# A change to a kernel

A Trainium2 kernel in raw Bass. Each change is traced through the code before it is run; then its result is given, and at the end why.

## The inputs

From the reference program:

~~~python
kernel_name = 'mk_adaln_ffn_d2_seqx_r8_23f270'
~~~

The reference program's inputs, by name, type and shape:

~~~text
x: float32 [2, 512, 128]
cond_1024: float32 [2, 128]
mask_Bx1x1xS_ff0: float32 [2, 1, 1, 512]
L0_cond_c_attn_w: float32 [128, 384]
L0_cond_c_attn_b: float32 [384]
L0_cond_c_proj_w: float32 [128, 128]
L0_cond_c_proj_b: float32 [128]
L0_cond_uk_w: float32 [128, 128]
L0_cond_uk_b: float32 [128]
L0_cond_uv_w: float32 [128, 128]
L0_cond_uv_b: float32 [128]
L0_ffn_expert_tokens: float32 [8, 128]
L0_ffn_W1: float32 [8, 128, 512]
L0_ffn_b1: float32 [8, 512]
L0_ffn_W2: float32 [8, 512, 512]
L0_ffn_b2: float32 [8, 512]
L0_ffn_W3: float32 [8, 512, 128]
L0_ffn_b3: float32 [8, 128]
L1_cond_weight: float32 [1, 128, 128, 1]
L1_ffn_gate_w: float32 [128, 8]
L1_ffn_c_fc: float32 [8, 128, 512]
L1_ffn_fc_bias: float32 [8, 1, 512]
L1_ffn_c_proj: float32 [8, 512, 128]
L1_ffn_proj_bias: float32 [8, 1, 128]
~~~

## The kernel

This version passes the check below. Parts that the changes do not touch are left out, as marked.

~~~python
from contextlib import ExitStack
import concourse.bass as bass
from concourse import mybir
ALU = mybir.AluOpType
ACT = mybir.ActivationFunctionType
F32 = mybir.dt.float32
BF16 = mybir.dt.bfloat16
F16 = mybir.dt.float16
I32 = mybir.dt.int32
U32 = mybir.dt.uint32
AX_X = mybir.AxisListType.X
P = 128
B, S, D = 2, 512, 128
R = S // P
H, HD = 16, 8
# ... lines 16 to 18 left out
E = 8
HID = 512
HC = HID // P
# ... lines 22 to 29 left out
IMG = 32
SLOTS0 = B * S
NB = (2 * B * S + E * (P - 1)) // P
CAP = int(1.25 * B * S * 2 / E)
CT = -(-CAP // P)
LAST = CAP - (CT - 1) * P
CLEAR_ROWS = 16
N_CLEAR = E * SLOTS0 // P // CLEAR_ROWS + 2
IN_UP = 16.0
W_UP = 128.0
DOWN = 1.0 / (IN_UP * W_UP)
PRODUCTS = ((0, 0), (0, 1), (1, 0))
W_TILES = HC * HC + 2 * HC
W_EARLY = HC * HC + HC
W_RING = 4
LEAD, UNROLL = 3, 4
# ... lines 46 to 51 stand in the diff
N_ROWS = ROW_IMG + B
def score_units():
    out = []
    for kc in range(KC):
        heads = 1 if kc < 2 else kc if kc == 2 else 4
# ... lines 57 to 63 left out
def build(nc, x, cond, mask, attn_w, attn_b, proj_w, proj_b, uk_w, uk_b, uv_w, uv_b,
          et, W1, b1, W2, b2, W3, b3, l1w, gate_w, c_fc, fc_b, c_proj, pr_b, out):
    ctx = ExitStack()
    with ctx:
# ... lines 68 to 74 left out
        x0_d = dram("x0_slots", (E * SLOTS0, 2 * D + 2), F16)
        x1_d = dram("x1_slots", (DUMP1 + P, D + 1), F32)
        y0_d = dram("y0_rows", (FREE1, D), F32)
        y1_d = dram("y1_rows", (FREE1 + E * CT * P, D), F32)
        def sb(name, shape, dt=F32, stack=ctx):
            return stack.enter_context(nc.sbuf_tensor(name, shape, dt))
        w2_sb = [[sb(f"w2_sb{k}{q}", [P, E * HID], F16) for q in range(2)] for k in range(HC)]
        zeros = w2_sb[HC - 1][0]
        w1_sb = [[sb(f"w1_sb{m}{q}", [P, E * P], F16) for q in range(2)] for m in range(HC)]
        w_ring = [sb(f"w_ring{n}", [P, E, P]) for n in range(W_RING)]
        x_sb = sb("x_sb", [P, B, R, D])
        sent = sb("sent", [P, B, 2, R, D + 1])
        ident = sb("ident", [P, P])
        identh = sb("identh", [P, P], F16)
# ... lines 89 to 102 left out
        free_row = sb("free_row", [P, E, CT])
        is_free = sb("is_free", [P, CT])
        top_v = sb("top_v", [P, B, R, 8])
        top_i = sb("top_i", [P, B, R, 8], U32)
        top_f = sb("top_f", [P, B, R, 8])
        oh = sb("oh", [P, 2, B, R, E])
        ohsum = sb("ohsum", [P, B, R, E])
# ... lines 110 to 112 left out
        pick = sb("pick", [P, 2, B, R, E])
        slot_f = sb("slot_f", [P, 2, B, R])
        rank_f = sb("rank_f", [P, 2, B, R])
        keep = sb("keep", [P, 2, B, R])
        slot0 = sb("slot0", [P, 2, B, R], I32)
        slot1 = sb("slot1", [P, 2, B, R], I32)
# ... lines 119 to 124 stand in the diff
        ended = sb("ended", [1, NB, E])
        endblk = sb("endblk", [1, NB, E])
        tabf = sb("tabf", [1, 5, NB])
        tab = sb("tab", [1, 2, NB], I32)
        with ExitStack() as at:
            with ExitStack() as pre:
# ... lines 131 to 135 left out
                part = sb("part", [P, 2 * B, 3, IMG + S], BF16, pre)
# ... lines 137 to 174 left out
        w3_sb = [[sb(f"w3_sb{k}{q}", [P, E * P], F16) for q in range(2)] for k in range(HC)]
        b3_sb = sb("b3_sb", [P, E * D])
        fc_sb = sb("fc_sb", [P, E, HID])
        cp_sb = sb("cp_sb", [P, E, HC, D])
        prb_sb = sb("prb_sb", [P, E, D])
        back = sb("back", [P, 2, B, R, D])
        id_all = sb("id_all", [P, NB], I32)
        id_now = sb("id_now", [P, 2], I32)
        id1 = sb("id1", [P, 4, CT], I32)
        xcT = sb("xcT", [P, B, R, P])
        with ExitStack() as f0:
            xg = sb("xg", [P, 2, 2 * D + 2], F16, f0)
            xgT = sb("xgT", [P, 2, 2, P], F16, f0)
            h32 = sb("h32", [P, 2, HID], F32, f0)
            z32 = sb("z32", [P, HID], F32, f0)
            h1 = sb("h1", [P, 2, 2, HID], F16, f0)
            h2 = sb("h2", [P, 2, 2, HID], F16, f0)
            y_sb = sb("y_sb", [P, 2, D], F32, f0)
        tg = sb("tg", [P, 2, CT, D + 1])
        tgT = sb("tgT", [P, 2, 2, CAP], F16)
# ... lines 195 to 200 stand in the diff
        (x_in, rows_in, wqkv_in, uk_in, cond_in, mask_in, misc_in, b3_in, w_hi, w_lo, l1w_in,
         zero_out) = sems(
            "x_in rows_in wqkv_in uk_in cond_in mask_in misc_in b3_in w_hi w_lo l1w_in "
            "zero_out")
        w_in = [sem(f"w_in{n}") for n in range(W_RING)]
        pool_step, dve_step, act_step, ident_ready, consts, zeroed = sems(
            "pool_step dve_step act_step ident_ready consts zeroed")
        (xT_done, xT_ready, cols_done, cols_ready, img_done, img_ready, qkv_done, qkv_ready, hi_ready,
         mid_ready, parts_ready, v_done, v_ready, simg_done, simg_ready, vimg_done, vimg_ready,
         var_ready, sqrt_ready, wc_ready, wcT_done, wcT_ready, mask_ready, kbd_ready, vplace_ready) = sems(
# ... lines 211 to 215 left out
        a_done, a_used, m_parts, s_done, exp_done, pv_done, o_ready, cnt_ready, slot_ready, tab_ready = sems(
# ... lines 217 to 219 left out
        sent0, tx_done, xgT_ready, mm1_done, gelu1_done, h1_ready, mm2_done, gelu2_done, h2_ready, \
            mm3_done, y_ready = sems(
                "sent0 tx_done xgT_ready mm1_done gelu1_done h1_ready mm2_done gelu2_done h2_ready "
                "mm3_done y_ready")
        hi1_ready, hi2_ready, z_copied, tz_done = sems("hi1_ready hi2_ready z_copied tz_done")
        xg_in = [sem(f"xg_in{n}") for n in range(2)]
        y_out = [sem(f"y_out{n}") for n in range(2)]
        back_in = [sem(f"back_in{n}") for n in range(B)]
        x1_ready, xc_done, xc_ready, xcT_done, xcT_ready, lg_done, cnt1_ready, rank1_done, slot1_ready, dl_ready, \
            th_ready, sent1 = sems(
# ... lines 230 to 235 stand in the diff
        z_out = [sem(f"z_out{n}") for n in range(2)]
        back1_in = [sem(f"back1_in{n}") for n in range(B)]
        def stepper(eng, stepped):
            steps = 0
            def step(ins):
                nonlocal steps
                steps += 1
                ins.then_inc(stepped, 1)
                eng.wait_ge(stepped, steps)
# ... lines 245 to 253 left out
        def chunk_units(kc):
            return [k + 1 for k, u in enumerate(UNITS) if u[0] == kc]
        def b_pieces():
            out = [[] for _ in range(groups + 1)]
            for c in range(groups * KC + 1):
                n, kc = divmod(c, KC)
# ... lines 260 to 262 left out
                if c:
                    out[n] += [("pv", *divmod(c - 1, KC))]
# ... lines 265 to 270 left out
        def merged(one, two):
            at = sorted([(i / len(one), 0, p) for i, p in enumerate(one)]
                        + [((i + 0.5) / len(two), 1, p) for i, p in enumerate(two)], key=lambda q: q[:2])
# ... lines 274 to 283 left out
        a_at = {p: i for i, p in enumerate(a_order)}
        pair = [ctx.enter_context(nc.psum_tensor(f"pair{n}", [P, 2, 512], F32)) for n in range(2)]
        single = [ctx.enter_context(nc.psum_tensor(f"bank{n}", [P, 512], F32)) for n in range(4, 8)]
        def bank(n):
            return pair[n // 2][:, n % 2, :] if n < 4 else single[n - 4][:, :]
        FC_BANKS = (2, 3, 6, 7)
        XC_BANKS = ((0, 1), (4, 5))
# ... lines 291 to 296 left out
        def chunk_of(w):
            n, k = divmod(w, NU)
# ... lines 299 to 309 left out
        def w_tile(n):
            cols_of = lambda c: slice(c * P, (c + 1) * P)
            by_expert = lambda t, at: t[:, :].rearrange("p (e n) -> p e n", e=E)[:, :, at]
            if n < HC * HC:
                k, m = divmod(n, HC)
                return W2[:, cols_of(k), cols_of(m)], [by_expert(t, cols_of(m)) for t in w2_sb[k]]
            k = (n - HC * HC) % HC
# ... lines 317 to 324 left out
        def _(sp):
# ... lines 326 to 337 left out
            def store_parts(b):
                for i in range(2):
# ... lines 340 to 343 left out
                    for c, m in enumerate(which):
                        sp.dma_start(rows[c * HD:(c + 1) * HD].rearrange("d h t -> h d t"),
                                     part[:, n, m, 0:width]).then_inc(rows_out[n], 16)
# ... lines 347 to 364 left out
            def load_a(n):
                b, g = divmod(n, NG)
# ... lines 367 to 371 left out
            def load_b(n):
                b, g = divmod(n, NG)
# ... lines 374 to 416 left out
                    load_block(j, LEAD + n, first[n])
            first = table(mybir.EngineType.SP, 1, REST, NB - REST)
            for i in range(REST, NB):
                load_block(0, i, first[i - REST])
# ... lines 421 to 437 stand in the diff
            for b in range(B):
                sp.wait_ge(r_ready, R * (b + 1))
                sp.dma_start(out[b].rearrange("(p r) d -> p r d", r=R), x_sb[:, b]).then_inc(out_sent, 16)
            sp.wait_ge(out_sent, 16 * B)
        @block.gpsimd
        def _(pool):
            step = stepper(pool, pool_step)
            step(pool.memset(ident[:, :], 0.0))
            pool.affine_select(out=ident[:, :], in_=ident[:, :], compare_op=ALU.not_equal, fill=1.0, base=0,
                               pattern=[[-1, P]], channel_multiplier=1).then_inc(ident_ready, 1)
# ... lines 448 to 453 left out
            pool.affine_select(out=identb[:, :], in_=identb[:, :], compare_op=ALU.not_equal, fill=1.0,
                               base=0, pattern=[[-1, P]], channel_multiplier=1)
            pool.affine_select(out=identh[:, :], in_=identh[:, :], compare_op=ALU.not_equal, fill=1.0,
                               base=0, pattern=[[-1, P]], channel_multiplier=1)
            pool.affine_select(out=causal_a[:, :], in_=causal_a[:, :], compare_op=ALU.is_ge, fill=MASKED,
                               base=0, pattern=[[-1, P]], channel_multiplier=1)
            pool.affine_select(out=causal_b[:, :], in_=causal_b[:, :], compare_op=ALU.is_ge, fill=MASKED,
                               base=0, pattern=[[1, P]], channel_multiplier=-1)
            pool.affine_select(out=tri[:, :], in_=tri[:, :], compare_op=ALU.is_ge, fill=0.0, base=-1,
                               pattern=[[1, P]], channel_multiplier=-1)
            pool.memset(mrowone[:, :, 1:IMG], 0.0)
            step(pool.affine_select(out=hmask[:, :], in_=hmask[:, :], compare_op=ALU.is_ge, fill=0.0,
                                    base=0, pattern=[[-HD, H]], channel_multiplier=1))
            step(pool.affine_select(out=hmask[:, :], in_=hmask[:, :], compare_op=ALU.is_ge, fill=0.0,
                                    base=HD - 1, pattern=[[HD, H]], channel_multiplier=-1))
            pool.tensor_copy(hsel[:, :, 0], hmask[:, :])
            pool.affine_select(out=place[:, :, 0:HD], in_=place[:, :, 0:HD], compare_op=ALU.not_equal,
                               fill=1.0, base=0, pattern=[[-HD, H], [-1, HD]], channel_multiplier=1)
            at_one = onec[:, :, HD].rearrange("p (g j) -> p g j", j=G)
# ... lines 473 to 478 stand in the diff
            pool.iota(bidx[:, :, :], [[1, NB], [0, E]], base=0, channel_multiplier=0, **any_f)
            for b in range(B):
                for k in range(2):
                    pool.iota(sent[:, b, k].bitcast(I32)[:, :, D], [[1, R]], base=1 + (k * B + b) * S,
                              channel_multiplier=R)
            pool.iota(free_row[:, :, :], [[CT * P, E], [P, CT]], base=FREE1, channel_multiplier=1, **any_f)
            pool.iota(dump[:, :], [[0, 1]], base=DUMP1, channel_multiplier=1, **any_f).then_inc(consts, 1)
# ... lines 486 to 495 left out
            x1_clear = x1_d[0:DUMP1].rearrange("(p w) d -> p w d", p=P)
# ... lines 497 to 506 left out
            def dispatch(b, k, slots, dst, signal):
                for r in range(R):
                    row = sent[:, b, k, r, :]
                    pool.indirect_dma_start(
                        dst, bass.IndirectOffsetOnAxis(ap=slots[:, k, b, r:r + 1], axis=0),
                        row.bitcast(F16) if dst is x0_d else row, None).then_inc(signal, 16)
# ... lines 513 to 519 left out
            for i in range(NB):
                if i < E // 2:
                    two = slice(2 * i, 2 * i + 2)
                    pool.dma_start(fc_sb[:, two, :], c_fc[two].rearrange("e p n -> p e n")).then_inc(l1w_in, 16)
                    pool.dma_start(cp_sb[:, two], c_proj[two].rearrange("e (c p) n -> p e c n", p=P)
                                   ).then_inc(l1w_in, 16)
                if i == E // 2:
                    pool.dma_start(prb_sb[:, :, :].rearrange("p e d -> p (e d)"),
                                   pr_b.rearrange("e o d -> (e o d)").partition_broadcast(P)
                                   ).then_inc(l1w_in, 16)
                if i:
                    pool.wait_ge(y_out[(i - 1) % 2], 16 * ((i - 1) // 2 + 1))
                pool.wait_ge(y_ready, i + 1)
                pool.indirect_dma_start(
                    y0_d, bass.IndirectOffsetOnAxis(ap=id_now[:, i % 2:i % 2 + 1], axis=0),
                    y_sb[:, i % 2, :], None).then_inc(y_out[i % 2], 16)
# ... lines 536 to 545 stand in the diff
                        y1_d, bass.IndirectOffsetOnAxis(ap=id1[0:k, e % 4, c:c + 1], axis=0),
                        z_sb[0:k, e % 2, c, :], None).then_inc(z_out[e % 2], 16)
        @block.scalar
        def _(act):
            act.dma_start(wqkv[:, :], attn_w).then_inc(wqkv_in, 16)
# ... lines 551 to 561 left out
            for n in range(2 * B):
                b, i = divmod(n, 2)
# ... lines 564 to 566 left out
                act.copy(part[:, n, 0, 0:w], src).then_inc(hi_ready, 1)
                act.wait_ge(mid_ready, n + 1)
                act.copy(part[:, n, 1, 0:w], res[:, i, 0:w]).then_inc(act_step, 1)
            def high_part(n):
                act.wait_ge(w_in[n % W_RING], 16 * (n // W_RING + 1))
                if n == (HC - 1) * HC:
                    act.wait_ge(zero_out, 16 * N_CLEAR)
                act.activation(w_tile(n)[1][0], w_ring[n % W_RING][:, :, :], ACT.Copy, scale=W_UP
# ... lines 575 to 602 left out
            def hidden_units(i, e, got, to, bias_row, done):
                for c in range(HC):
                    ins = act.activation(to[:, c * P:(c + 1) * P], got[:, c * P:(c + 1) * P], ACT.Gelu,
                                         bias=cols[:, bass.ds(e * HC + (bias_row + c), 1)], scale=DOWN)
# ... lines 607 to 630 left out
                for n in range(UNROLL):
                    gelu1(j, LEAD + n + 2, of[n + 2])
                    gelu2(j, LEAD + n, of[n])
            of = table(mybir.EngineType.Activation, 0, REST, NB - REST)
            for i in range(REST, NB):
# ... lines 636 to 651 stand in the diff
                    if e and c % 2 == 0:
                        act.wait_ge(hT_ready, 2 * e - 1 + c // 2)
                    act.activation(h1_32[:, c, :], bank(FC_BANKS[c])[:, 0:CAP], ACT.Gelu,
                                   bias=cols[:, ROW_FC + e * HC + c:ROW_FC + e * HC + c + 1], scale=DOWN
                                   ).then_inc(hid_done, 1)
                    if c % 2:
                        act.wait_ge(hid_done, e * HC + c + 1)
                        if e >= 2:
                            act.wait_ge(z_done, e - 1)
                        act.activation(hT[:, e % 2, 0, c - 1:c + 1, :], h1_32[:, c - 1:c + 1, :], ACT.Copy,
                                       scale=IN_UP).then_inc(hT_hi, 1)
        @block.tensor
        def _(pe):
            mm, tr = pe.matmul, pe.transpose
# ... lines 666 to 678 left out
            mm(bank(4), wqkv[:, 0:D], xT[:, 0, :], start=True, stop=True).then_inc(qkv_done, 1)
            mm(bank(5), wqkv[:, D:2 * D], xT[:, 0, :], start=True, stop=True).then_inc(qkv_done, 1)
            pe.wait_ge(cols_ready, 1)
            mm(bank(3)[:, 0:B], ukT, cols[:, ROW_IMG:ROW_IMG + B], start=True, stop=True)
            mm(bank(3)[:, B:2 * B], uvT, cols[:, ROW_IMG:ROW_IMG + B], start=True, stop=True
               ).then_inc(img_done, 1)
            pe.wait_ge(xT_ready, 2)
            mm(bank(6), wqkv[:, 0:D], xT[:, 1, :], start=True, stop=True).then_inc(qkv_done, 1)
            mm(bank(7), wqkv[:, D:2 * D], xT[:, 1, :], start=True, stop=True).then_inc(qkv_done, 1)
            for b in range(B):
                for kc in range(KC):
                    ins = mm(bank(b)[:, kc * P:(kc + 1) * P], xT[:, b, kc * P:(kc + 1) * P],
# ... lines 691 to 693 left out
            for b in range(B):
                pe.wait_ge(vplace_ready, b + 1)
                for g in range(NG):
                    ins = mm(bank(3)[:, g * P:(g + 1) * P],
# ... lines 698 to 702 left out
            for b in range(B):
                pe.wait_ge(qkv_ready, 2 * b + 1)
                for t in range(KC):
                    at_c = (b * KC + t) * H
                    ins = mm(bank(2)[:, at_c:at_c + H], q32[:, b, t * P:(t + 1) * P], kimg_bd[:, b, :],
# ... lines 708 to 718 left out
            def score(n, t, hp):
                b, g = divmod(n, NG)
                pe.wait_ge(qka_in[n % 2], 32 * (n // 2 + 1))
                n_keys = (t + 1) * P
                for i in range(2):
                    j = 2 * hp + i
                    to = a_bank(("score", n, t, hp))[:, i, :]
                    mm(to[:, 0:n_keys], qa[:, n % 2, j, t * P:(t + 1) * P],
                       ka[:, n % 2, j, IMG:IMG + n_keys], start=True, stop=False)
                    ins = mm(to[:, t * P:n_keys], identb[:, :], causal_a[:, :], start=False, stop=True)
                return ins
            def second_scores(n, k):
                v = s_index(n, k)
                to = bank(4 + v % 3)
# ... lines 733 to 767 left out
            for piece in schedule:
# ... lines 769 to 777 left out
                to = a_bank(piece)[:, 0, :]
                if kind == "score":
                    ins = score(*arg)
                elif kind == "maxT":
                    pe.wait_ge(m_parts, arg[0] + 1)
                    to = to.bitcast(BF16)
# ... lines 784 to 821 left out
            def transpose_x(j, c):
# ... lines 823 to 826 left out
                to = bank(0).bitcast(F16)
# ... lines 828 to 840 left out
            def second_layer(j, c, e):
# ... lines 842 to 845 left out
                for k in range(HC):
                    for n, (wq, hq) in enumerate(PRODUCTS):
                        ins = mm(bank(3), h1[:, s, hq, k * P:(k + 1) * P], w2_sb[k][wq][:, bass.ds(e * HID, HID)],
                                 start=(k == 0 and n == 0), stop=(k == HC - 1 and n == len(PRODUCTS) - 1))
                ins.then_inc(mm2_done, 1)
            def transpose_z(j, c):
# ... lines 852 to 855 left out
                for m in range(HC):
                    ins = tr(bank(4)[:, m * P:(m + 1) * P], z32[:, m * P:(m + 1) * P], ident[:, :])
                ins.then_inc(tz_done, 1)
            def third_layer(j, c, e):
# ... lines 860 to 863 left out
                for k in range(HC):
                    for n, (wq, hq) in enumerate(PRODUCTS):
                        ins = mm(bank(5)[:, 0:D], h2[:, s, hq, k * P:(k + 1) * P],
                                 w3_sb[k][wq][:, bass.ds(e * P, P)], start=(k == 0 and n == 0),
                                 stop=(k == HC - 1 and n == len(PRODUCTS) - 1))
# ... lines 869 to 905 left out
            def logits(b):
                pe.wait_ge(xcT_ready, b + 1)
                for r in range(R):
                    ins = mm(bank(2 + b)[:, r * E:(r + 1) * E], xcT[:, b, r, :], gate_sb[:, :], start=True,
                             stop=True)
                ins.then_inc(lg_done, 1)
            for b in range(B):
                for r in range(R):
                    pe.wait_ge(x1_ready, b * R + r + 1)
                    ins = mm(bank(XC_BANKS[b][1])[:, r * D:(r + 1) * D], x_sb[:, b, r, :], wcT_sb[:, b, :],
                             start=True, stop=True)
                ins.then_inc(xcT_done, 1)
                for r in range(R):
                    ins = mm(bank(XC_BANKS[b][0])[:, r * D:(r + 1) * D], wcT_sb[:, b, :], x_sb[:, b, r, :],
                             start=True, stop=True)
                ins.then_inc(xc_done, 1)
                logits(b)
            c1 = cntb[:, :, :, :].rearrange("p k b e -> p (k b) e")
            for n in range(2 * B):
                if n < 2:
                    pe.wait_ge(cnt1_ready, n + 1)
                to = bank(6 if n == 0 else 7)[:, n * E:(n + 1) * E]
                ins = mm(to, tri[:, :], c1[:, n, :], start=True, stop=(n == 0))
                for before in range(n):
# ... lines 930 to 944 stand in the diff
                    if e:
                        pe.wait_ge(hid_done, n - HC + 1)
                    for i, (wq, xq) in enumerate(PRODUCTS):
                        ins = mm(bank(FC_BANKS[c])[:, 0:CAP], fc16[wq][:, e, c * P:(c + 1) * P],
                                 tgT[:, e % 2, xq, :], start=(i == 0), stop=(i == len(PRODUCTS) - 1))
                    ins.then_inc(fc_done, 1)
            def project(e):
                pe.wait_ge(hT_ready, (e + 1) * 2)
                if e >= 2:
                    pe.wait_ge(z_ready, e - 1)
                for t in range(CT):
                    k = P if t < CT - 1 else LAST
                    for c in range(HC):
                        for i, (wq, hq) in enumerate(PRODUCTS):
                            ins = mm(bank(4 + e % 2)[0:k, t * P:t * P + D],
# ... lines 960 to 970 stand in the diff
                    hidden(e + 1)
                project(e)
        @block.vector
        def _(dve):
            step = stepper(dve, dve_step)
            tt, ts, copy = dve.tensor_tensor, dve.tensor_scalar, dve.tensor_copy
# ... lines 977 to 979 left out
            for b in range(B):
                step(dve.scalar_tensor_tensor(out=wc_sb[:, b, :], in0=lw_sb, scalar=float(D) ** -0.5,
                                              in1=cond_bc[:, b, :], op0=ALU.mult, op1=ALU.mult))
                step(dve.tensor_tensor_reduce(out=sq_sb, in0=wc_sb[:, b, :], in1=wc_sb[:, b, :], scale=1.0,
                                              scalar=0.0, op0=ALU.mult, op1=ALU.add,
                                              accum_out=nrm[:, b, 0:1]))
            ts(nrm[:, :, 1], nrm[:, :, 0], 1e-8, None, ALU.add).then_inc(var_ready, 1)
            dve.wait_ge(mask_in, 16)
            step(copy(mpart[:, 0, :], mask_sb[:, :]))
            step(tt(mres[:, :], mask_sb[:, :], mpart[:, 0, :], ALU.subtract))
            step(copy(mpart[:, 1, :], mres[:, :]))
            tt(mpart[:, 2, :], mres[:, :], mpart[:, 1, :], ALU.subtract).then_inc(mask_ready, 1)
            for b in range(B):
                dve.wait_ge(xT_done, b + 1)
                copy(xT[:, b, :].rearrange("d (p r) -> d r p", r=R),
                     bank(b).rearrange("d (r p) -> d r p", r=R)).then_inc(xT_ready, 1)
            dve.wait_ge(cols_done, 1)
            copy(cols[:, :], bank(2)[:, 0:N_ROWS])
            copy(ukT, bank(2)[:, P:2 * P])
            copy(uvT, bank(2)[:, 2 * P:3 * P]).then_inc(cols_ready, 1)
            dve.wait_ge(cols_ready, 1)
            def qkv(n):
                b, i = divmod(n, 2)
                dve.wait_ge(qkv_done, n + 1)
                if i == 0:
                    ts(q32[:, b, :], bank(4 + n), cols[:, ROW_QKV:ROW_QKV + 1], SM_SCALE, ALU.add, ALU.mult
                       ).then_inc(qkv_ready, 1)
                else:
                    ts(k32[:, b, IMG:], bank(4 + n), cols[:, ROW_QKV + 1:ROW_QKV + 2], None, ALU.add
                       ).then_inc(qkv_ready, 1)
            def residue(n):
                b, i = divmod(n, 2)
# ... lines 1012 to 1014 left out
                tt(res[:, i, 0:w], src, part[:, n, 0, 0:w], ALU.subtract).then_inc(mid_ready, 1)
            def last_part(n):
                b, i = divmod(n, 2)
                w = IMG + S if i else S
                dve.wait_ge(act_step, n + 1)
                tt(part[:, n, 2, 0:w], res[:, i, 0:w], part[:, n, 1, 0:w], ALU.subtract
# ... lines 1021 to 1024 left out
            step(ts(vimg[:, :], bank(3)[:, B:2 * B], cols[:, ROW_UV:ROW_UV + 1], None, ALU.add))
            step(ts(k32[:, :, 0], bank(3)[:, 0:B], cols[:, ROW_UK:ROW_UK + 1], None, ALU.add))
# ... lines 1027 to 1029 left out
            for b in range(B):
                ins = ts(kimg_bd[:, b, :], hmask[:, :], k32[:, b, 0:1], None, ALU.mult)
# ... lines 1032 to 1034 left out
            ts(vplace, place, vimg[:, 0:1], None, ALU.mult).then_inc(vplace_ready, 1)
# ... lines 1036 to 1038 left out
            for b in range(B):
                dve.wait_ge(v_done, b + 1)
                tt(v_sb[:, b, :, :, 0:HD], bank(b).rearrange("p (k h d) -> p k h d", k=KC, h=H),
                   vb_bc[:, :].rearrange("p (o h d) -> p o h d", o=1, h=H).broadcast_to([P, KC, H, HD]),
                   ALU.add).then_inc(v_ready, 1)
            dve.wait_ge(vimg_done, 1)
            tt(vimg_bd[:, 0], bank(3).rearrange("p (h c) -> p h c", c=32), onec, ALU.add
               ).then_inc(vimg_ready, 1)
            ts(vplace, place, vimg[:, 1:2], None, ALU.mult).then_inc(vplace_ready, 1)
# ... lines 1048 to 1067 left out
            copy(wcT_sb[:, :, :].rearrange("p b i -> p (b i)"), bank(3)[:, 0:B * P]).then_inc(wcT_ready, 1)
            dve.wait_ge(simg_ready, 1)
            def low_part(n):
                dve.wait_ge(w_hi, n + 1)
                _, (hi, lo) = w_tile(n)
                dve.scalar_tensor_tensor(out=lo, in0=w_ring[n % W_RING][:, :, :], scalar=W_UP, in1=hi,
                                         op0=ALU.mult, op1=ALU.subtract).then_inc(w_lo, 1)
            def maxima(n, first, last):
# ... lines 1076 to 1081 left out
                for at_step in range(first, last):
# ... lines 1083 to 1092 left out
                    else:
                        tt(mp[:, :, 2, :], mr[:, :, :], mp[:, :, 1, :], ALU.subtract).then_inc(m_parts, 1)
# ... lines 1095 to 1106 left out
            for piece in schedule:
# ... lines 1108 to 1112 left out
                if kind == "pv":
                    n, kc = arg
                    if kc == KC - 1:
# ... lines 1116 to 1118 left out
                        copy(o_sb[:, n % O_RING, :], bank(7)).then_inc(o_ready, 1)
# ... lines 1120 to 1132 left out
                elif kind == "maxT":
# ... lines 1134 to 1136 left out
                    copy(mrow[:, n % 2, :], flat.bitcast(BF16)[0:3 * G, 0:S]).then_inc(a_used, 1)
# ... lines 1138 to 1145 left out
                elif kind == "onT":
                    b, r = arg
                    copy(onT[:, r, :], flat[:, 0:P]).then_inc(a_used, 1)
                elif kind == "aT":
                    b, = arg
                    ts(aT[:, :, :].rearrange("p r q -> p (r q)"), flat, cols[:, ROW_PROJ:ROW_PROJ + 1], None,
                       ALU.add).then_inc(a_used, 1)
# ... lines 1153 to 1162 left out
                elif kind == "route":
                    b, = arg
                    copy(lg[:, b].rearrange("p r e -> p (r e)"), flat[:, 0:R * E]).then_inc(a_used, 1)
# ... lines 1166 to 1170 left out
                    copy(cntb[:, 0, b, :], cnt[:, 0, b, :]).then_inc(cnt_ready, 1)
                elif kind == "count":
                    b, = arg
                    tt(rank[:, 0, b, 0, :], flat[:, 0:E], base0[:, :], ALU.add).then_inc(a_used, 1)
# ... lines 1175 to 1181 left out
                    copy(slot0[:, :, b, :], slot_f[:, :, b, :]).then_inc(slot_ready, 1)
                else:
# ... lines 1184 to 1198 left out
                    step(ts(tabf[:, 3, :], tabf[:, 2, :], float(P), None, ALU.mult))
                    step(dve.scalar_tensor_tensor(out=tabf[:, 4, :], in0=tabf[:, 0, :], scalar=float(SLOTS0),
                                                  in1=tabf[:, 3, :], op0=ALU.mult, op1=ALU.add))
                    ts(tab[:, 0, :], tabf[:, 0, :], float(E - 1), None, ALU.min)
                    ts(tab[:, 1, :], tabf[:, 4, :], float(E * SLOTS0 - P), None, ALU.min
                       ).then_inc(tab_ready, 1)
            def copy_x(j, c):
# ... lines 1206 to 1209 left out
                copy(id_all[:, bass.ds(i, 1)], xg[:, s, 2 * D:].bitcast(I32))
                copy(xgT[:, s].rearrange("p q n -> p (q n)"), bank(0).bitcast(F16)[:, 0:2 * P]
                     ).then_inc(xgT_ready, 1)
            def copy_z(j, c):
# ... lines 1214 to 1217 left out
                copy(z32[:, :], bank(3)).then_inc(z_copied, 1)
            def split_1(j, c):
# ... lines 1220 to 1223 left out
                ts(h1[:, s, 0, :], h32[:, 0], IN_UP, None, ALU.mult).then_inc(hi1_ready, 1)
                dve.wait_ge(hi1_ready, i + 1)
                dve.scalar_tensor_tensor(out=h1[:, s, 1, :], in0=h32[:, 0], scalar=IN_UP, in1=h1[:, s, 0, :],
                                         op0=ALU.mult, op1=ALU.subtract).then_inc(h1_ready, 1)
            def split_2(j, c):
# ... lines 1229 to 1232 left out
                ts(h2[:, s, 0, :], h32[:, 1], IN_UP, None, ALU.mult).then_inc(hi2_ready, 1)
                dve.wait_ge(hi2_ready, i + 1)
                dve.scalar_tensor_tensor(out=h2[:, s, 1, :], in0=h32[:, 1], scalar=IN_UP, in1=h2[:, s, 0, :],
                                         op0=ALU.mult, op1=ALU.subtract).then_inc(h2_ready, 1)
            def result(j, c, e):
# ... lines 1238 to 1242 left out
                copy(id_now[:, s:s + 1], id_all[:, bass.ds(i, 1)])
                dve.scalar_tensor_tensor(out=y_sb[:, s, :], in0=bank(5)[:, 0:D], scalar=DOWN,
                                         in1=b3_sb[:, bass.ds(e * D, D)], op0=ALU.mult, op1=ALU.add
# ... lines 1246 to 1272 left out
            for i in range(REST, NB):
                copy_z(0, i)
                if i + 3 < NB:
                    copy_x(0, i + 3)
                if i + 2 < NB:
                    split_1(0, i + 2)
# ... lines 1279 to 1284 stand in the diff
                for r in range(R):
                    dve.scalar_tensor_tensor(out=x_sb[:, b, r, :], in0=back[:, 0, b, r, :], scalar=0.5,
# ... lines 1287 to 1297 stand in the diff
                choose(b)
                step(dve.tensor_reduce(cnt[:, :, b, :], oh[:, :, b].rearrange("p k r e -> p k e r"), AX_X,
                                       ALU.add))
                copy(cntb[:, :, b, :], cnt[:, :, b, :]).then_inc(cnt1_ready, 1)
            def slots(first, last, got):
# ... lines 1303 to 1305 left out
                oh_s = oh[:, :, :, :, :].rearrange(sets)[:, first:last]
                step(copy(rank_s[:, :, 0, :], got.rearrange("p (q e) -> p q e", e=E)))
                for r in range(1, R):
                    step(tt(rank_s[:, :, r, :], rank_s[:, :, r - 1, :], oh_s[:, :, r - 1, :], ALU.add))
                flat4 = lambda t: t.rearrange("p q r e -> p (q r) e")
                flat3 = lambda t: t[:, :, :, :].rearrange("p k b r -> p (k b r)")[:, first * R:last * R]
                pick_f = flat4(pick[:, :, :, :, :].rearrange(sets)[:, first:last])
                step(tt(pick_f, flat4(oh_s), flat4(rank_s), ALU.mult))
                step(dve.tensor_reduce(flat3(rank_f), pick_f, AX_X, ALU.add))
                ts(flat3(keep), flat3(rank_f), float(CAP), None, ALU.is_lt)
                for q in range(first, last):
                    ins = dve.scalar_tensor_tensor(out=slot_f[:, q // B, q % B, :], in0=top_f[:, q % B, :, q // B],
                                                   scalar=float(CAP), in1=rank_f[:, q // B, q % B, :],
                                                   op0=ALU.mult, op1=ALU.add)
                step(ins)
                step(dve.scalar_tensor_tensor(out=flat3(slot_f), in0=flat3(slot_f), scalar=dump[:, 0:1],
# ... lines 1322 to 1348 stand in the diff
                                         ).then_inc(tgT_ready, 1)
            def split_h(e):
                for half in range(2):
                    mine = slice(2 * half, 2 * half + 2)
                    dve.wait_ge(hT_hi, 2 * e + half + 1)
                    dve.scalar_tensor_tensor(out=hT[:, e % 2, 1, mine, :], in0=h1_32[:, mine, :], scalar=IN_UP,
                                             in1=hT[:, e % 2, 0, mine, :], op0=ALU.mult, op1=ALU.subtract
                                             ).then_inc(hT_ready, 1)
            def add_bias(e):
                dve.wait_ge(z_done, e + 1)
                if e >= 2:
                    dve.wait_ge(z_out[e % 2], 16 * CT * (e // 2))
                got = bank(4 + e % 2)
                dve.scalar_tensor_tensor(out=z_sb[:, e % 2, 0:CT - 1, :],
                                         in0=got[:, 0:(CT - 1) * D].rearrange("p (c d) -> p c d", d=D),
                                         scalar=DOWN, in1=prb_sb[:, e:e + 1, :].broadcast_to([P, CT - 1, D]),
                                         op0=ALU.mult, op1=ALU.add)
                dve.scalar_tensor_tensor(out=z_sb[0:LAST, e % 2, CT - 1, :],
# ... lines 1367 to 1383 stand in the diff
                    split_h(e + 1)
                add_bias(e)
            for q in range(B * R):
                b, r = divmod(q, R)
                if r == 0:
                    dve.wait_ge(back1_in[b], 32)
                step(dve.scalar_tensor_tensor(out=x_sb[:, b, r, :], in0=back[:, 0, b, r, :],
                                              scalar=p_sb[:, 0, b, r:r + 1], in1=x_sb[:, b, r, :],
                                              op0=ALU.mult, op1=ALU.add))
                dve.scalar_tensor_tensor(out=x_sb[:, b, r, :], in0=back[:, 1, b, r, :],
                                         scalar=p_sb[:, 1, b, r:r + 1], in1=x_sb[:, b, r, :],
                                         op0=ALU.mult, op1=ALU.add).then_inc(r_ready, 1)
# ... lines 1396 to 1401 left out
def kernel(**inputs):
# ... lines 1403 to 1412 left out
    for i, (shape, dtype) in enumerate(_OUTS):
# ... lines 1414 to 1418 left out
~~~

## The check

Each version is built for the chip and then run in the instruction-level simulator with its race detector on. The run must end, and the outputs must be finite and agree with the reference within bounds. A version can fail by a data race, a semaphore race, a deadlock, NaN or inf, wrong values, a read of memory that it has not written, or a refusal by the build. The simulator fills memory that was never written with NaN and refuses most reads of bytes that still belong to an earlier tile. The race detector takes semaphore waits and drains, with what follows from them, as order. Queue order serves between TensorE's matmuls and transposes, except in the row-tile case below; on another engine it does not order a compute instruction's write after an earlier compute instruction's read, whatever the distance. It also counts as data races, when nothing orders them, two engines on one PSUM bank and 32-partition quadrant, reads included; two matmuls from different row tiles of one tiling mode into one bank and quadrant; and two Pool instructions in which different Q7 cores both read or both write the same 16 partitions, the cores being counted from each operand's start partition. A wait on an engine's compute instruction covers its earlier compute instructions. Most reads of SBUF or PSUM bytes last written under another tensor's name are refused, padding included.

## Change 1, to the kernel above

~~~diff
--- before.py
+++ after.py
@@ -46,6 +46,8 @@
 LOOPS = (NB - LEAD - 4) // UNROLL
 REST = LEAD + LOOPS * UNROLL
 DUMP1 = E * CAP
+EARLY = 2
+PREPARED = 5
 ROW_B1, ROW_B2, ROW_FC, ROW_QKV, ROW_PROJ, ROW_UK, ROW_UV, ROW_ET, ROW_IMG = (
     0, E * HC, 2 * E * HC, 3 * E * HC, 3 * E * HC + 3, 3 * E * HC + 4, 3 * E * HC + 5,
     3 * E * HC + 6, 3 * E * HC + 6 + E)
@@ -119,6 +121,8 @@
         p_sb = sb("p_sb", [P, 2, B, R])
         dl = sb("dl", [P, B, R])
         th = sb("th", [P, B, R])
+        sel = sb("sel", [P, B, R, E])
+        slot_no = sb("slot_no", [P, CAP], F16)
         nbge = sb("nbge", [1, E, SLOTS0 // P])
         nblk = sb("nblk", [1, E])
         cumb = sb("cumb", [1, E])
@@ -195,6 +199,12 @@
         hT = sb("hT", [P, 2, 2, HC, CAP], F16)
         z_sb = sb("z_sb", [P, 2, CT, D])
         fc16, cp16 = ([t[:, :].rearrange("p (e n) -> p e n", e=E) for t in w2_sb[k]] for k in range(2))
+        onehot = [t[:, 0:B * R * CAP].rearrange("p (q n) -> p q n", q=B * R)
+                  for t in (w2_sb[2][1], w2_sb[3][1])]
+        xc16 = [w2_sb[3][0][:, q * B * R * D:(q + 1) * B * R * D].rearrange("p (b n) -> p b n", b=B)
+                for q in range(2)]
+        tg_early = [w1_sb[e][0][:, :].bitcast(F32)[:, 0:CT * (D + 1)].rearrange("p (c d) -> p c d", c=CT)
+                    for e in range(EARLY)]
         h1_32 = w2_sb[2][0][:, :].bitcast(F32)[:, 0:HC * CAP].rearrange("p (c n) -> p c n", c=HC)
         def sems(names):
             return [sem(n) for n in names.split()]
@@ -230,6 +240,8 @@
                 "x1_ready xc_done xc_ready xcT_done xcT_ready lg_done cnt1_ready rank1_done slot1_ready dl_ready "
                 "th_ready sent1")
         fc_hi, fc_lo, hid_done, hT_hi = sems("fc_hi fc_lo hid_done hT_hi")
+        xc_hi, xc_lo, onehot_ready, early_done, tgT_hi, early_in, id_ready = sems(
+            "xc_hi xc_lo onehot_ready early_done tgT_hi early_in id_ready")
         tt_done, tgT_ready, fc_done, hT_ready, z_done, z_ready, r_ready, out_sent = sems(
             "tt_done tgT_ready fc_done hT_ready z_done z_ready r_ready out_sent")
         tg_in = [sem(f"tg_in{n}") for n in range(2)]
@@ -421,17 +433,19 @@
             for s in range(2):
                 sp.wait_ge(y_out[s], 16 * ((NB - s + 1) // 2))
             collect(y0_d, back_in)
-            def load_expert(e):
-                if e >= 2:
+            def load_expert(e, to, signal):
+                if e >= EARLY + 2:
                     sp.wait_ge(tgT_ready, e - 1)
                 whole = e * CAP + (CT - 1) * P
-                sp.dma_start(tg[:, e % 2, 0:CT - 1], x1_d[e * CAP:whole, :]
-                             .rearrange("(c p) d -> p c d", p=P)).then_inc(tg_in[e % 2], 16)
-                sp.dma_start(tg[0:LAST, e % 2, CT - 1], x1_d[whole:whole + LAST, :]
-                             ).then_inc(tg_in[e % 2], 16)
+                sp.dma_start(to[:, 0:CT - 1], x1_d[e * CAP:whole, :]
+                             .rearrange("(c p) d -> p c d", p=P)).then_inc(signal, 16)
+                sp.dma_start(to[0:LAST, CT - 1], x1_d[whole:whole + LAST, :]).then_inc(signal, 16)
             sp.wait_ge(sent1, 16 * B * R * 2)
-            for e in range(E):
-                load_expert(e)
+            for e in (EARLY, EARLY + 1, *range(EARLY), *range(EARLY + 2, E)):
+                if e < EARLY:
+                    load_expert(e, tg_early[e], early_in)
+                else:
+                    load_expert(e, tg[:, e % 2], tg_in[e % 2])
             for s in range(2):
                 sp.wait_ge(z_out[s], 16 * CT * (E // 2))
             collect(y1_d, back1_in)
@@ -473,6 +487,7 @@
             pool.affine_select(out=at_one, in_=at_one, compare_op=ALU.not_equal, fill=1.0, base=0,
                                pattern=[[0, NG], [-32, G]], channel_multiplier=1)
             any_f = {"allow_small_or_imprecise_dtypes": True}
+            pool.iota(slot_no[:, :], [[1, CAP]], base=1, channel_multiplier=0, **any_f)
             pool.iota(iota_e[:, :, :], [[0, R], [1, E]], base=0, channel_multiplier=0, **any_f)
             pool.iota(base0[:, :], [[SLOTS0, E]], base=0, channel_multiplier=0, **any_f)
             pool.iota(tcut[:, :, :], [[0, E], [P, SLOTS0 // P]], base=0, channel_multiplier=0, **any_f)
@@ -536,10 +551,13 @@
             for n in range(2 * B):
                 k, b = divmod(n, B)
                 if n < 2:
+                    pool.wait_ge(xc_ready, 2 * (n + 1))
                     pool.wait_ge(slot1_ready, n + 1)
                 dispatch(b, k, slot1, x1_d, sent1)
             for e in range(E):
                 pool.wait_ge(z_ready, e + 1)
+                if e < EARLY:
+                    pool.wait_ge(id_ready, e + 1)
                 for c in range(CT):
                     k = P if c < CT - 1 else LAST
                     pool.indirect_dma_start(
@@ -636,16 +654,27 @@
                 if i + 2 < NB:
                     gelu1(0, i + 2, of[i + 2 - REST])
                 gelu2(0, i, of[i - REST])
-            for b in range(B):
-                act.wait_ge(xcT_done, b + 1)
-                act.copy(xcT[:, b].rearrange("p r n -> p (r n)"), bank(XC_BANKS[b][1])).then_inc(xcT_ready, 1)
-            act.wait_ge(dl_ready, 1)
-            act.activation(th[:, :, :], dl[:, :, :], ACT.Tanh, scale=0.5).then_inc(th_ready, 1)
             act.wait_ge(l1w_in, 16 * (E + 1))
             for e in range(E):
                 act.activation(fc16[0][:, e], fc_sb[:, e], ACT.Copy, scale=W_UP)
                 act.activation(cp16[0][:, e], cp_sb[:, e].rearrange("p c d -> p (c d)"), ACT.Copy, scale=W_UP
                                ).then_inc(fc_hi, 1)
+            for b in range(B):
+                act.wait_ge(xcT_done, b + 1)
+                act.copy(xcT[:, b].rearrange("p r n -> p (r n)"), bank(XC_BANKS[b][1])).then_inc(xcT_ready, 1)
+                act.wait_ge(xc_done, b + 1)
+                for k in range(2):
+                    act.copy(sent[:, b, k, :, 0:D],
+                             bank(XC_BANKS[b][0]).rearrange("p (r d) -> p r d", d=D)
+                             ).then_inc(xc_ready, 1)
+                act.activation(xc16[0][:, b], bank(XC_BANKS[b][0]), ACT.Copy, scale=IN_UP).then_inc(xc_hi, 1)
+            for e in range(EARLY):
+                act.wait_ge(early_done, 2 * e + 1)
+                if e >= 2:
+                    act.wait_ge(fc_done, (e - 1) * HC)
+                act.copy(tgT[:, e % 2, 0, :], bank(0)[:, 0:CAP]).then_inc(tgT_hi, 1)
+            act.wait_ge(dl_ready, 1)
+            act.activation(th[:, :, :], dl[:, :, :], ACT.Tanh, scale=0.5).then_inc(th_ready, 1)
             for e in range(E):
                 for c in range(HC):
                     act.wait_ge(fc_done, e * HC + c + 1)
@@ -930,15 +959,26 @@
                     ins = mm(to, onesb[:, :], c1[:, before, :], start=False, stop=(before == n - 1))
                 if n in (0, 2 * B - 1):
                     ins.then_inc(rank1_done, 1)
+            def gather(e):
+                for part, (parts_made, bank_read) in enumerate(((xc_hi, tgT_hi), (xc_lo, tgT_ready))):
+                    pe.wait_ge(parts_made, B)
+                    if e:
+                        pe.wait_ge(bank_read, e)
+                    for q in range(B * R):
+                        pe.wait_ge(onehot_ready, e * B * R + q + 1)
+                        b, r = divmod(q, R)
+                        ins = mm(bank(part)[:, 0:CAP], xc16[part][:, b, r * D:(r + 1) * D], onehot[e % 2][:, q, :],
+                                 start=(q == 0), stop=(q == B * R - 1))
+                    ins.then_inc(early_done, 1)
             def transpose_t(e):
-                pe.wait_ge(tg_in[e % 2], 32 * (e // 2 + 1))
-                if e >= 2:
-                    pe.wait_ge(tgT_ready, e - 1)
+                pe.wait_ge(tg_in[e % 2], 32 * ((e - EARLY) // 2 + 1))
+                pe.wait_ge(tgT_ready, max(e - 1, EARLY))
                 for c in range(CT):
                     k = P if c < CT - 1 else LAST
                     ins = tr(bank(e % 2)[:, c * P:c * P + k], tg[0:k, e % 2, c, 0:D], ident[0:k, 0:k])
                 ins.then_inc(tt_done, 1)
             def hidden(e):
+                pe.wait_ge(fc_lo, e + 1)
                 pe.wait_ge(tgT_ready, e + 1)
                 for c in range(HC):
                     n = e * HC + c
@@ -960,11 +1000,18 @@
                                      hT[:, e % 2, hq, c, t * P:t * P + k], cp16[wq][:, e, c * D:(c + 1) * D],
                                      start=(c == 0 and i == 0), stop=(c == HC - 1 and i == len(PRODUCTS) - 1))
                 ins.then_inc(z_done, 1)
-            pe.wait_ge(fc_lo, E)
-            transpose_t(0)
-            transpose_t(1)
-            hidden(0)
-            for e in range(E):
+            gather(0)
+            for e in range(EARLY):
+                if e + 1 < EARLY:
+                    gather(e + 1)
+                hidden(e)
+                if e:
+                    project(e - 1)
+            project(EARLY - 1)
+            transpose_t(EARLY)
+            transpose_t(EARLY + 1)
+            hidden(EARLY)
+            for e in range(EARLY, E):
                 if e + 2 < E:
                     transpose_t(e + 2)
                 if e + 1 < E:
@@ -1279,6 +1326,15 @@
                 result(0, i - 1, of[i - REST])
                 split_2(0, i)
             result(0, NB - 1, of[NB - REST])
+            def split_weights(e):
+                dve.wait_ge(fc_hi, e + 1)
+                for raw, (hi, lo) in ((fc_sb[:, e], fc16), (cp_sb[:, e].rearrange("p c d -> p (c d)"), cp16)):
+                    ins = dve.scalar_tensor_tensor(out=lo[:, e], in0=raw, scalar=W_UP, in1=hi[:, e],
+                                                   op0=ALU.mult, op1=ALU.subtract)
+                ins.then_inc(fc_lo, 1)
+            dve.wait_ge(l1w_in, 16 * (E + 1))
+            for e in range(PREPARED):
+                split_weights(e)
             for b in range(B):
                 dve.wait_ge(back_in[b], 32)
                 step(tt(back[:, 0, b], back[:, 0, b], back[:, 1, b], ALU.add))
@@ -1287,11 +1343,8 @@
                                              in1=x_sb[:, b, r, :], op0=ALU.mult, op1=ALU.add
                                              ).then_inc(x1_ready, 1)
             dve.memset(tg[:, :, CT - 1, :], 0.0)
-            def copy_xc(b):
-                dve.wait_ge(xc_done, b + 1)
-                for k in range(2):
-                    ins = copy(sent[:, b, k, :, 0:D], bank(XC_BANKS[b][0]).rearrange("p (r d) -> p r d", d=D))
-                ins.then_inc(xc_ready, 1)
+            for e in range(EARLY):
+                dve.memset(tg_early[e][:, CT - 1, :], 0.0)
             def choices(b):
                 dve.wait_ge(lg_done, b + 1)
                 step(copy(lg[:, b].rearrange("p r e -> p (r e)"), bank(2 + b)[:, 0:R * E]))
@@ -1322,27 +1375,38 @@
                                               in1=flat3(keep), op0=ALU.subtract, op1=ALU.mult))
                 ts(flat3(slot1), flat3(slot_f), dump[:, 0:1], None, ALU.add).then_inc(slot1_ready, 1)
             choices(0)
-            copy_xc(0)
             dve.wait_ge(rank1_done, 1)
             slots(0, 1, bank(6)[:, 0:E])
             choices(1)
-            copy_xc(1)
             dve.wait_ge(rank1_done, 2)
             slots(1, 2 * B, bank(7)[:, E:2 * B * E])
-            tt(dl[:, :, :], top_v[:, :, :, 0], top_v[:, :, :, 1], ALU.subtract).then_inc(dl_ready, 1)
-            dve.wait_ge(th_ready, 1)
-            ts(p_sb[:, 0], th[:, :, :], 0.5, 0.5, ALU.mult, ALU.add)
-            step(ts(p_sb[:, 1], th[:, :, :], -0.5, 0.5, ALU.mult, ALU.add))
+            tt(ohsum[:, :, :, :], oh[:, 0], oh[:, 1], ALU.add)
+            step(tt(sel[:, :, :, :], pick[:, 0], pick[:, 1], ALU.add))
+            step(tt(sel[:, :, :, :], sel[:, :, :, :], ohsum[:, :, :, :], ALU.add))
+            def mark(e):
+                if e >= 2:
+                    dve.wait_ge(early_done, 2 * (e - 1))
+                for q in range(B * R):
+                    b, r = divmod(q, R)
+                    ts(onehot[e % 2][:, q, :], slot_no[:, :], sel[:, b, r, e:e + 1], None, ALU.is_equal
+                       ).then_inc(onehot_ready, 1)
+            def copy_low(e):
+                dve.wait_ge(early_done, 2 * e + 2)
+                dve.wait_ge(tgT_hi, e + 1)
+                if e >= 2:
+                    dve.wait_ge(fc_done, (e - 1) * HC)
+                copy(tgT[:, e % 2, 1, :], bank(1)[:, 0:CAP]).then_inc(tgT_ready, 1)
+            def result_rows(e, ids):
+                step(ts(is_free[:, :], ids, 0.0, None, ALU.is_equal))
+                step(tt(is_free[:, :], is_free[:, :], free_row[:, e, :], ALU.mult))
+                return tt(id1[:, e % 4, :], is_free[:, :], ids, ALU.add)
             def copy_t(e):
                 dve.wait_ge(tt_done, e + 1)
                 if e >= 2:
                     dve.wait_ge(fc_done, (e - 1) * HC)
                 if e >= 4:
                     dve.wait_ge(z_out[e % 2], 16 * CT * (e // 2 - 1))
-                ids = tg[:, e % 2].bitcast(I32)
-                step(ts(is_free[:, :], ids[:, :, D], 0.0, None, ALU.is_equal))
-                step(tt(is_free[:, :], is_free[:, :], free_row[:, e, :], ALU.mult))
-                tt(id1[:, e % 4, :], is_free[:, :], ids[:, :, D], ALU.add)
+                result_rows(e, tg[:, e % 2].bitcast(I32)[:, :, D])
                 step(ts(tgT[:, e % 2, 0, :], bank(e % 2)[:, 0:CAP], IN_UP, None, ALU.mult))
                 dve.scalar_tensor_tensor(out=tgT[:, e % 2, 1, :], in0=bank(e % 2)[:, 0:CAP], scalar=IN_UP,
                                          in1=tgT[:, e % 2, 0, :], op0=ALU.mult, op1=ALU.subtract
@@ -1367,17 +1431,38 @@
                                          in0=got[0:LAST, (CT - 1) * D:CT * D], scalar=DOWN,
                                          in1=prb_sb[0:LAST, e, :], op0=ALU.mult, op1=ALU.add
                                          ).then_inc(z_ready, 1)
-            dve.wait_ge(l1w_in, 16 * (E + 1))
-            for e in range(E):
-                dve.wait_ge(fc_hi, e + 1)
-                for raw, (hi, lo) in ((fc_sb[:, e], fc16), (cp_sb[:, e].rearrange("p c d -> p (c d)"), cp16)):
-                    ins = dve.scalar_tensor_tensor(out=lo[:, e], in0=raw, scalar=W_UP, in1=hi[:, e],
-                                                   op0=ALU.mult, op1=ALU.subtract)
-                ins.then_inc(fc_lo, 1)
-            copy_t(0)
-            copy_t(1)
-            split_h(0)
-            for e in range(E):
+            mark(0)
+            for b in range(B):
+                dve.wait_ge(xc_hi, b + 1)
+                dve.scalar_tensor_tensor(out=xc16[1][:, b].rearrange("p (r d) -> p r d", d=D),
+                                         in0=sent[:, b, 0, :, 0:D], scalar=IN_UP,
+                                         in1=xc16[0][:, b].rearrange("p (r d) -> p r d", d=D),
+                                         op0=ALU.mult, op1=ALU.subtract).then_inc(xc_lo, 1)
+            for e in range(EARLY):
+                if e + 1 < EARLY:
+                    mark(e + 1)
+                copy_low(e)
+                if e:
+                    split_h(e - 1)
+                    if e >= 2:
+                        add_bias(e - 2)
+            tt(dl[:, :, :], top_v[:, :, :, 0], top_v[:, :, :, 1], ALU.subtract).then_inc(dl_ready, 1)
+            dve.wait_ge(th_ready, 1)
+            ts(p_sb[:, 0], th[:, :, :], 0.5, 0.5, ALU.mult, ALU.add)
+            step(ts(p_sb[:, 1], th[:, :, :], -0.5, 0.5, ALU.mult, ALU.add))
+            if EARLY >= 2:
+                add_bias(EARLY - 2)
+            split_h(EARLY - 1)
+            add_bias(EARLY - 1)
+            for e in range(PREPARED, E):
+                split_weights(e)
+            dve.wait_ge(early_in, 32 * EARLY)
+            for e in range(EARLY):
+                result_rows(e, tg_early[e].bitcast(I32)[:, :, D]).then_inc(id_ready, 1)
+            copy_t(EARLY)
+            copy_t(EARLY + 1)
+            split_h(EARLY)
+            for e in range(EARLY, E):
                 if e + 2 < E:
                     copy_t(e + 2)
                 if e + 1 < E:
~~~

### Trace

1. The hunks in order.
- Constants: EARLY = 2, PREPARED = 5.
- SBUF: new `sel` [P,2,4,8] fp32 and `slot_no` [P,320] fp16.
- Views: `onehot` over w2_sb[2][1] and w2_sb[3][1], `xc16` over w2_sb[3][0], `tg_early` over w1_sb[0][0] and w1_sb[1][0].
- Semaphores: xc_hi, xc_lo, onehot_ready, early_done, tgT_hi, early_in, id_ready.
- SP: loads experts 2, 3, 0, 1, 4..7; experts 0 and 1 go to `tg_early` on early_in.
- Pool: iota for `slot_no`; waits on xc_ready and id_ready.
- ACT: weight high parts move earlier; it writes `sent`, `xc16[0]` and the tgT high half; the `dl_ready` wait and Tanh move behind these.
- PE: `gather` into banks 0 and 1; changed `transpose_t` waits; new order of hidden and project.
- DVE: `split_weights`, memsets of `tg_early`, `sel`, `mark`, `copy_low`, `result_rows`; `copy_xc` is removed; `dl` and `p_sb` move later.

2. Sizes. CAP = int(1.25·2·512·2/8) = 320, CT = 3, LAST = 64. `onehot` takes 8·320 = 2560 of 4096 fp16. `xc16` takes 2·1024 = 2048 of 4096. `tg_early` takes 3·129 = 387 fp32 of the 512 in a [P, 1024] fp16 tensor. The growth is 256 B for `sel` and 640 B for `slot_no`, per partition. All views lie inside their tensors.

3. Do the aliases overwrite live layer-0 weights? DVE reaches `mark(0)` and the memsets after `result(0, NB - 1, ...)` and after `back_in`, which SP fills only once y_out is complete. Every layer-0 product precedes that. ACT writes `xc16[0]` after `xc_done`, whose matmuls wait on `x1_ready`, itself incremented after back_in. The moved `fc16[0]`/`cp16[0]` writes touch w2_sb[0] and w2_sb[1]. They follow `gelu2` of the last block, which consumes z made from the second layer; the waits inside gelu2 are left out. The printed dataflow (mm2_done, z_copied, tz_done) makes that layer earlier. No failure shows here.

4. Are `xc16`, `sent` and the banks ordered? ACT copies bank XC_BANKS[b][0] to `sent[:, b, k, :, 0:D]` twice, one xc_ready each, so 2 after b = 0 and 4 after b = 1. Pool waits 2·(n+1), which is 2 and 4: it matches. xc_hi follows those copies, so DVE's `wait_ge(xc_hi, b + 1)` covers its read of `sent`. PE's gather writes bank 0 after `xc_hi >= 2` and bank 1 after `xc_lo >= 2`. Both follow ACT's last reads of banks 0, 1, 4 and 5. This closes at `pe.wait_ge(parts_made, B)`.

5. Gather trips. `mark(0)` gives onehot_ready 8 and gather(0) waits 1..8, then early_done becomes 1 and 2. ACT waits 1, copies tgT high, tgT_hi = 1. DVE runs `mark(1)` (onehot_ready 16), then `copy_low(0)` waits early_done 2 and tgT_hi 1, giving tgT_ready = 1. gather(1) part 0 waits tgT_hi 1 and part 1 waits tgT_ready 1; early_done reaches 3 and 4. ACT waits 3, giving tgT_hi = 2. DVE's `copy_low(1)` waits 4 and 2, giving tgT_ready = 2. This far everything advances.

6. Is the marking itself sound? `pick` is oh·rank, so adding both picks and both one-hots gives rank+1 for a chosen expert and 0 otherwise. `slot_no` holds 1..320, exact in fp16. A token over capacity matches nothing. `slot_no` is written by Pool before the instruction that raises `consts`; DVE's wait on it is in left-out lines. The last `sel` write is stepped before `mark` reads it as a scalar.

7. What does DVE do next? In the early loop at e = 1 the code runs `copy_low(1)` and then
`if e: split_h(e - 1)`, so `split_h(0)`. Its first line is `dve.wait_ge(hT_hi, 2 * e + half + 1)`, which is hT_hi >= 1. Who raises hT_hi? Only the ACT loop over E, at `scale=IN_UP).then_inc(hT_hi, 1)`.

8. Where is ACT then? After the EARLY loop its stream is
`act.wait_ge(dl_ready, 1)`, then the Tanh, and only then `for e in range(E)` with the Gelus. dl_ready is raised by DVE in `tt(dl[...], ...).then_inc(dl_ready, 1)`. That line stands after `for e in range(EARLY)` and so after split_h(0). The old line beside `slots(1, ...)` is removed by the diff, so no earlier increment remains.

9. Does that close a cycle? DVE waits hT_hi >= 1 inside split_h(0). ACT waits dl_ready >= 1 in front of the instruction that raises hT_hi. DVE's next instructions cannot issue past a blocked wait. PE finishes hidden(0), which needs `fc_lo >= 1` (PREPARED = 5 supplies 5) and tgT_ready 1, so fc_done reaches 4. hidden(1) then waits `hid_done >= 1` and stops too, since ACT has not started. The values freeze at hT_hi = 0 and dl_ready = 0. The cycle needs no particular timing.

10. Is the later part sound if this cycle were absent? PE runs `transpose_t(2)` and `transpose_t(3)`, raising tt_done to 1 and 2; the gathers raise early_done instead. DVE's `copy_t(EARLY)` still says `dve.wait_ge(tt_done, e + 1)`, i.e. 3. PE's next instruction group is `hidden(EARLY)`, which waits tgT_ready >= 3. copy_low has given 2, and the third comes from copy_t(2). The third tt_done would come from `transpose_t(4)`, behind hidden(2), and that too waits tgT_ready >= max(3, 2) = 3. This is a second, independent cycle. It would be escaped only if a hidden line raised tt_done, but in the kernel before the change the waits e+1 matched one increment per expert.

11. Remaining places. `transpose_t(e)` waits 32·((e−2)//2+1): 32 for e = 2 and 3, 64 for 4 and 5, 96 for 6 and 7, matching the SP loads. SP's load of e = 4 waits tgT_ready 3, the release of slot 0 by copy_t(2), and it too would stay blocked. early_in is waited at its full 64. Pool waits id_ready 1 and 2 for experts 0 and 1; DVE raises them after `early_in`, which depends on sent1, itself behind slot1_ready and xc_ready. Nothing there needs z_out, so that part has no cycle.

12. Could a race be reported first? The DVE memsets of `tg_early` precede slot1_ready, which Pool waits on before dispatch, and SP waits sent1 before its loads. gather(1) part 0 reuses bank 0 behind tgT_hi 1, and part 1 reuses bank 1 behind tgT_ready 1. FC banks 2, 3, 6 and 7 are written only after tgT_ready 1, which is behind DVE's reads of logits and ranks. Each closes on a wait.

13. Weighing. The dl_ready/hT_hi cycle between DVE and ACT is certain and comes first. The tt_done count stands behind it as a second certain block. No race, bad value or illegal operand was found in front of either. The forecast is a hang, with DVE in split_h(0) and ACT at dl_ready.

Verdict before the run: it deadlocks (chance of passing: 2 in 100).

### Result

The version deadlocked.

~~~text
DeadlockException: Deadlock detected!
simulate(): machine quiescent with 52 timeline(s) still parked — deadlock:
  core 0 I-1882: parked on SemWait { wait: SyncWait { sync_type: semaphore, id: 197, ant_name: Some("dl_ready"), wait_mode: sem_ge_imm, wait_value: Some(1), wait_reg: None }, receive_overhead_ns: 8 }
  core 0 I-321: parked on SemWait { wait: SyncWait { sync_type: semaphore, id: 212, ant_name: Some("tgT_ready"), wait_mode: sem_ge_imm, wait_value: Some(3), wait_reg: None }, receive_overhead_ns: 0 }
  core 0 I-4597: parked on SemWait { wait: SyncWait { sync_type: semaphore, id: 202, ant_name: Some("hid_done"), wait_mode: sem_ge_imm, wait_value: Some(1), wait_reg: None }, receive_overhead_ns: 29 }
[cut]
~~~

## Trying a fix

Steps 7 to 9 found this: `dl_ready` 1 is ACT's wait, `hid_done` 1 is PE's in `hidden(1)`, and `tgT_ready` 3 is SP's load of expert 4. The list is cut. Step 10's `tt_done` count needs repair too; so does unordered reuse of `is_free` in `result_rows`.

~~~diff
--- before.py
+++ after.py
@@ -1381,4 +1381,5 @@
             dve.wait_ge(rank1_done, 2)
             slots(1, 2 * B, bank(7)[:, E:2 * B * E])
+            tt(dl[:, :, :], top_v[:, :, :, 0], top_v[:, :, :, 1], ALU.subtract).then_inc(dl_ready, 1)
             tt(ohsum[:, :, :, :], oh[:, 0], oh[:, 1], ALU.add)
             step(tt(sel[:, :, :, :], pick[:, 0], pick[:, 1], ALU.add))
@@ -1402,5 +1403,5 @@
                 return tt(id1[:, e % 4, :], is_free[:, :], ids, ALU.add)
             def copy_t(e):
-                dve.wait_ge(tt_done, e + 1)
+                dve.wait_ge(tt_done, e - EARLY + 1)
                 if e >= 2:
                     dve.wait_ge(fc_done, (e - 1) * HC)
@@ -1447,5 +1448,4 @@
                     if e >= 2:
                         add_bias(e - 2)
-            tt(dl[:, :, :], top_v[:, :, :, 0], top_v[:, :, :, 1], ALU.subtract).then_inc(dl_ready, 1)
             dve.wait_ge(th_ready, 1)
             ts(p_sb[:, 0], th[:, :, :], 0.5, 0.5, ALU.mult, ALU.add)
@@ -1460,4 +1460,5 @@
             for e in range(EARLY):
                 result_rows(e, tg_early[e].bitcast(I32)[:, :, D]).then_inc(id_ready, 1)
+                dve.wait_ge(id_ready, e + 1)
             copy_t(EARLY)
             copy_t(EARLY + 1)
~~~

Raising `dl_ready` before the early loop lets ACT reach the Gelus that feed `split_h(0)`. `copy_t(2)` to `copy_t(7)` then wait for `tt_done` 1 to 6, one per transpose. The wait on `id_ready` completes each read of `is_free` before the next `result_rows` writes it. It adds no cycle, since DVE itself raises that count. Left-out waits and a race hidden by the deadlock remain the risk; a pass is likely. Chance of passing: 85 in 100.

The patched version passed the check.

The pass confirms that the three changes together end the hang. It tests none of them alone, so the `tt_done` and `is_free` hunks rest on the code, and the patched version was not run on a chip. The patch cures the fault and keeps the change's early work. It gives up only DVE running on past the `is_free` reads. The `dl` line could stand anywhere between `slots(1, ...)` and the early loop.

## Why change 1 failed

An engine's stream stops at a wait, so an increment placed behind it cannot release the engine that the wait depends on. Before the change `dl_ready` was raised straight after `slots(1, ...)`, ahead of every `split_h`, and each expert raised `tt_done` once.

A chip would hang too: the Trainium skill's page on debugging hangs lists unsatisfiable semaphore waits as a cause. Not run there.

The trace in hindsight. The forecast was right, and steps 7 to 9 decided it. Step 10's second cycle recounts correctly, but the failing run never reached it; the patched version changes its count. Steps 3 and 6 leaned partly on left-out lines.

Step 11 looked at `id_ready` but missed that `result_rows(1)` writes `is_free` with nothing ordering it after the read in `result_rows(0)`. On DVE, queue order does not serve for that. Before the change, the stepped write of `tgT` in `copy_t` covered that read. In the failing version this race lies behind the first deadlock but ahead of the second, since DVE calls `result_rows` before `copy_t(EARLY)`. Step 13's finding of no race in front of either deadlock is therefore wrong for the second one. The write of `is_free` in `copy_t(2)` is likewise unordered after the read in `result_rows(1)`, but it lies behind the second deadlock; the patch's wait for `id_ready` 2 orders it. No run showed the race by itself.

To carry over. When a change puts early work for some experts ahead of the main loops, list each engine's new order of waits and increments and look for a pair that each stand before the other's increment. Recount every `e + 1` wait on a semaphore that the early experts no longer raise. Where a helper is split out of a longer function, check that, on an engine other than TensorE, a wait or a drain still orders its last read of a shared buffer before the next call's write.
